# A change to a kernel

A Trainium2 kernel in raw Bass. Each change is traced through the code before it is run; then its result is given, and at the end why.

## The inputs

The reference program's inputs, by name, type and shape:

~~~text
x: float32 [8, 1024, 512]
cond_1024: float32 [8, 512]
L0_cond_Wqkv: float32 [512, 1536]
L0_cond_bqkv: float32 [1536]
L0_cond_Wproj: float32 [512, 512]
L0_cond_bproj: float32 [512]
L0_cond_W1: float32 [512, 2048]
L0_cond_b1: float32 [2048]
L0_cond_W2: float32 [2048, 512]
L0_cond_b2: float32 [512]
L0_cond_Wt: float32 [512, 3072]
L0_cond_bt: float32 [3072]
L0_cond_g1: float32 [512]
L0_cond_be1: float32 [512]
L0_cond_g2: float32 [512]
L0_cond_be2: float32 [512]
L1_cond_w_proj: float32 [1024, 512]
L1_cond_b_proj: float32 [1024]
L1_cond_rms_weight: float32 [512]
~~~

## The kernel

This version passes the check below. Parts that the changes do not touch are left out, as marked.

~~~python
# ... lines 1 to 3 stand in the diff
from concourse import mybir
def build_block(nc, t, out):
    fp32 = mybir.dt.float32
    fp32r = mybir.dt.float32r
    ALU = mybir.AluOpType
    ACT = mybir.ActivationFunctionType
    AX = mybir.AxisListType
    B, L, D = t["x"].shape
    P = 128
    H, HD = 16, 32
# ... lines 14 to 16 left out
    CH = 512
    NCH = L // CH
    TT = CH // P
    NG = H * HD // P
    GH = P // HD
    KT = L // P
    LN_EPS, RMS_EPS, Q_EPS = 1e-5, 1e-6, 1e-5
    SCALE = float(HD) ** -0.5
    ROUND = 12582912.0
    NC = B * NCH
    RAW = 3 * D // 2
    WR = t["w_projT"].shape[1] // P
    BT, GAMMA, BETA, BQK, B1 = 0, (24, 32), (28, 36), 40, 48
    GATE1, GATE1_BIAS, GATE2, GATE2_BIAS, RMS_SCALE, RMS_SHIFT = range(6)
    PARTS = 3 * HD
    ROWS = PARTS + 2
    NU = B * NG * NCH
# ... lines 34 to 54 stand in the diff
        def sem(name):
            return whole.enter_context(nc.semaphore(name))
        def sems(name, n):
            return [sem(f"{name}{i}") for i in range(n)]
        ALIGN, COARSE = 32, 512
        holes = [[-(-nc.sbuf_base // ALIGN) * ALIGN, nc.sbuf_top // ALIGN * ALIGN]]
        class Region:
            def __init__(self, top=False):
                self.spans, self.top = [], top
            def __call__(self, name, shape, dt=fp32, coarse=False):
# ... lines 65 to 73 left out
                if self.top:
                    self.spans.append((at, hole[1]))
                    hole[1] = at
                else:
                    self.spans.append((hole[0], at + size))
                    hole[0] = at + size
                return nc.alloc_sbuf_tensor_at(name, shape, dt, offset=at)
            def close(self):
                cuts = sorted([list(x) for x in self.spans] + [x for x in holes if x[0] < x[1]])
                holes[:] = []
                for lo, hi in cuts:
                    if holes and holes[-1][1] == lo:
                        holes[-1][1] = hi
                    else:
                        holes.append([lo, hi])
        keep = Region()
        ident = keep("ident", [P, P], coarse=True)
        ones = keep("ones", [P, HD])
# ... lines 92 to 120 left out
        siluT = s0("siluT", [P, KD, HD])
# ... lines 122 to 132 left out
        cqT = sq("cqT", [P, KD, HD])
# ... lines 134 to 138 left out
        early = Region(top=True)
        wproj_region = Region(top=True)
        k_stack = [early("k_stack0", [ROWS, GH, L], fp32r)]
        q_stack = [None, early("q_stack1", [ROWS, GH, CH], fp32r)]
        v_group = [early("v_group0", [P, KT, P], coarse=True)]
        q_stack[0] = early("q_stack0", [ROWS, GH, CH], fp32r)
        max_part = early("max_part", [P, N_MAX])
        max_q = early("max_q", [P, GH * TT])
        negmax_hi = early("negmax_hi", [GH * TT, P], fp32r)
        negmax_lo = early("negmax_lo", [GH * TT, P], fp32r)
        probs_own = [early("probs0", [P, GH, CH], coarse=True)]
# ... lines 150 to 154 left out
        k_stack.append(s2("k_stack1", [ROWS, GH, L], fp32r))
        q_stack.append(s2("q_stack2", [ROWS, GH, CH], fp32r))
        probs_own += [s2(f"probs{kt}", [P, GH, CH], coarse=True) for kt in range(1, KT - ROTATING)]
        probs_round = [s2(f"probs_round{i}", [P, GH, CH], coarse=True) for i in range(ROTATING)]
        v_group.append(s2("v_group1", [P, KT, P], coarse=True))
        attn = [s2("attn_other", [P, NG, L]), project_region("attn_last", [P, NG, L])]
        attn_hi = [project_region(f"attn_hi{i}", [P, NG, P], fp32r) for i in range(2)]
        attn_lo = [project_region(f"attn_lo{i}", [P, NG, P], fp32r) for i in range(2)]
# ... lines 163 to 165 left out
        den_inv = project_region("den_inv", [P, CH // HD])
# ... lines 167 to 170 left out
        early.close()
# ... lines 172 to 177 left out
        def piece_buffers(count):
            for n in range(len(w1_hi), len(w1_hi) + count):
                w1_hi.append(s3(f"w1_hi{n}", [P, KD, HB * P], fp32r))
                w1_lo.append(s3(f"w1_lo{n}", [P, KD, HB * P], fp32r))
                w2_hi.append(s3(f"w2_hi{n}", [P, HB, D], fp32r))
                w2_lo.append(s3(f"w2_lo{n}", [P, HB, D], fp32r))
# ... lines 184 to 195 left out
        x1.append(s3("x1_1", [P, TT, D]))
# ... lines 197 to 199 left out
        psum = whole.enter_context(nc.psum_tensor("psum", [P, 8, 512], fp32))
# ... lines 201 to 217 left out
        pe_proj1, act_qk, dve_evict1 = sem("pe_proj1"), sem("act_qk"), sem("dve_evict1")
# ... lines 219 to 225 left out
                                            sem("a_cq"), sem("a_out_bias"))
        a_wproj = sem("a_wproj")
        pe_smax, dve_smax, dve_gather = sem("pe_smax"), sem("dve_smax"), sem("dve_gather")
        dve_neghi = sem("dve_neghi")
        pe_st, act_exp, pe_pv, act_weighted = (sem("pe_st"), sem("act_exp"), sem("pe_pv"),
                                               sem("act_weighted"))
        pe_merged = sem("pe_merged")
        pool_sum, pe_den, dve_turned, dve_recip, dve_spread, dve_attn = (
            sem("pool_sum"), sem("pe_den"), sem("dve_turned"), sem("dve_recip"),
# ... lines 235 to 240 stand in the diff
        a_wr, act_w12, pool_w12 = sems("a_wr", 3), sem("act_w12"), sem("pool_w12")
        a_x1, a_g1b, a_r3, a_y = sems("a_x1", 2), sem("a_gate1_bias"), sem("a_rows3"), sems("a_y", 2)
        a_gr, pool_x1 = sem("a_gated_read"), sem("pool_x1")
        dve_norm2, act_sqrt2, dve_xn2 = sem("dve_norm2"), sem("act_sqrt2"), sem("dve_xn2")
        pe_tr2, dve_full2, act_h2, dve_lo2 = (sem("pe_tr2"), sem("dve_full2"), sem("act_h2"),
                                              sem("dve_lo2"))
        pe_up, act_g, act_ghi, dve_glo, pe_down = (sem("pe_up"), sem("act_g"), sem("act_ghi"),
                                                   sem("dve_glo"), sem("pe_down"))
# ... lines 249 to 273 left out
        def wp_piece(r):
            k, part = divmod(r, WR // KD)
# ... lines 276 to 280 left out
        POOL_STEPS = [(what, POOL_ORDER[i - 1:i] == "-") for i, what in enumerate(POOL_ORDER)
# ... lines 282 to 284 left out
        MERGED = [to for _, to in PAIRS.values()]
        LAST_SUMS = [kt for kt in SUMS if kt not in MERGED]
        def sums_done(u, kt):
            return len(SUMS) * u + (LAST_SUMS if u == NU - 2 else SUMS).index(kt) + 1
        def sp_stage1(sp):
# ... lines 290 to 314 left out
            for c in range(NC):
                b, half = divmod(c, NCH)
                for j in range(2 * KD):
                    n = c * 2 * KD + j
                    sp.wait_ge(act_qk, n + 1)
                    sp.wait_ge(dve_evict1, c * 12 + j + 1)
# ... lines 321 to 350 left out
                for i in range(TT):
                    n = c * TT + i
                    at = half * CH + i * P
                    sp.wait_ge(dve_evict1, c * 12 + 8 + i + 1)
# ... lines 355 to 364 left out
        def load_xT_part(sp, c, k):
            b, half = divmod(c, NCH)
# ... lines 367 to 369 left out
        def load_x_part(sp, c, i):
            b, half = divmod(c, NCH)
# ... lines 372 to 383 left out
        def x_chunk(c):
            b, half = divmod(c, NCH)
# ... lines 386 to 434 left out
        def load_keys(sp, G, parts=(0, 1, 2)):
            b, g = divmod(G, NG)
            at = D + g * P
            for n in parts:
                part = n % 2
                sp.dma_start(
                    k_stack[G % 2][n * HD:(n + 1) * HD, :, :].bitcast(fp32),
                    qk_dram[b, part, at:at + P, :].rearrange("(h d) t -> d h t", h=GH)
                ).then_inc(a_k[G % 2], 16)
        def load_values(sp, G):
            b, g = divmod(G, NG)
# ... lines 446 to 448 left out
        def load_q(sp, u):
            G, h = divmod(u, NCH)
            b, g = divmod(G, NG)
            for n, part in enumerate((0, 0, 1)):
                sp.dma_start(
                    q_stack[u % 3][n * HD:(n + 1) * HD, :, :].bitcast(fp32),
                    qk_dram[b, part, g * P:(g + 1) * P, h * CH:(h + 1) * CH]
                    .rearrange("(h d) t -> d h t", h=GH)).then_inc(a_q[u % 3], 16)
        def send_max(sp, u):
            sp.wait_ge(dve_neghi, u + 1)
            sp.wait_ge(dve_smax, ring_of_send(u) + 1)
            if u >= 3:
                sp.wait_ge(pe_st, (u - 2) * 32)
            for n, m in enumerate((negmax_hi, negmax_lo)):
                sp.dma_start(q_stack[u % 3][PARTS + n:PARTS + n + 1, :, :].bitcast(fp32),
                             m[:, :].bitcast(fp32)).then_inc(a_m[u % 3], 16)
        def ring_of_send(u):
            if u == 0:
                return N_MAX
            return N_MAX * (u + 1) + u
# ... lines 469 to 477 left out
        def pe_norm_rows(pe, half, n):
            if half == 0:
                pe.wait_ge(act_silu, 1)
                pe.wait_ge(a_wt[(0, 2)[n]], 16)
                bank = MM[2 + n]
            else:
# ... lines 484 to 488 left out
                bank = SIDE
            for k in range(KD):
                i = pe.matmul(psum[k * HD:(k + 1) * HD, bank, :], siluT[:, k, :],
# ... lines 492 to 512 left out
        def pe_side_work(pe, step):
# ... lines 514 to 518 left out
            elif k in (2, 3):
# ... lines 520 to 522 left out
                for kk in range(KD):
                    i = pe.matmul(psum[kk * HD:(kk + 1) * HD, (SIDE, TR[0])[half], :], siluT[:, kk, :],
# ... lines 525 to 538 left out
                i.then_inc(pe_side, 1)
            elif k == 43:
                for n in range(2):
                    if n == 0:
                        pe.wait_ge(side_free, 6)
                    for kk in range(KD):
                        i = pe.matmul(psum[kk * HD:(kk + 1) * HD, (SIDE, TR[0])[n], :], cqT[:, kk, :],
                                      wp[:, kk, n * D:(n + 1) * D], start=True, stop=True)
                    i.then_inc(pe_side, 1)
# ... lines 548 to 553 stand in the diff
                return
            at.n += 1
            G = u // NCH
            h, rest = divmod(n, TT * NCH)
            i, kh = divmod(rest, NCH)
# ... lines 559 to 574 stand in the diff
            for n in range(2):
                pe_norm_rows(pe, 0, n)
            pe.wait_ge(pool_const, 2)
            pe_norm_vectors(pe, 0)
            for f in range(KD):
                pe_features(pe, f)
            def early():
                if at.n < N_MAX + LEAD:
                    pe_maximum(pe, at)
            pe_first_products(pe)
            for c in range(NC):
                hi, lo = hT[c % 2]
                last = c == NC - 1
                for j in range(3 * KD):
# ... lines 589 to 592 left out
                    if n >= len(MM):
                        pe.wait_ge(dve_evict1, n - len(MM) + 1)
# ... lines 595 to 605 left out
                        if last and j == 2 * KD:
                            pe_send_max(pe, at, 0)
                        cut = slice((j - 2 * KD) * P, (j - 2 * KD + 1) * P)
                        terms = [(hi[:, k, cut], lo[:, k, cut], wqkv_hi[:, k, 2 * D:3 * D],
                                  wqkv_lo[:, k, 2 * D:3 * D]) for k in range(KD)]
                    if last and 1 <= j <= KD:
                        early()
                    if n >= len(MM):
                        three_pass(pe, psum[:, bank1(n), :], terms,
# ... lines 615 to 620 stand in the diff
            for k in range(KD):
                pe.wait_ge(act_feat, k + 1)
                pe.wait_ge(dve_lo, k + 1)
                pe.wait_ge(act_wsplit, k + 1)
                pe.wait_ge(pool_wsplit, k + 1)
                for j in range(len(MM)):
                    cut = slice(j * P, (j + 1) * P)
                    left, right, out = wqkv_hi[:, k, cut], hi[:, k, :], psum[:, bank1(j), :]
# ... lines 629 to 633 left out
        def act_stage1(act):
# ... lines 635 to 647 left out
            for c in range(NC):
                last = c == NC - 1
                if last:
                    act.wait_ge(a_wproj, 16)
                    act.wait_ge(side_free, 8)
                    act.activation(wproj_hi[:, :, :], probs_own[0][:, :, :],
                                   ACT.Copy).then_inc(act_wprojhi, 1)
# ... lines 655 to 672 left out
            act.activation(exp_probe[:, :], ones[:, 0:1], ACT.Exp)
# ... lines 674 to 679 left out
        def act_norm_rows(act, half, n):
# ... lines 681 to 683 left out
            act.activation(ln_rows[:, n, :], psum[:, SIDE if half else MM[2 + n], :],
                           ACT.Copy).then_inc(act_rows, 1)
        def act_split_wqkv(act, n, k):
            act.wait_ge(a_wraw[k], 16 * (n + 1))
            act.activation(wqkv_hi[:, k, n * RAW:(n + 1) * RAW], wqkv_raw[k][:, :],
                           ACT.Copy).then_inc(act_wsplit, 1)
# ... lines 690 to 721 left out
        def dve_normalise(dve):
            dve.wait_ge(act_sqrt1, 1)
            for i in range(TT):
                s = dve.tensor_scalar(xn[:, i, :], x_in[:, i, :], moments[:, i, 0:1],
                                      inv_std[:, i:i + 1], ALU.subtract, ALU.mult)
# ... lines 727 to 758 left out
        def dve_feature(dve, c, f):
# ... lines 760 to 772 left out
            if c:
                dve.tensor_tensor(h_full[n % 2][:, :], xT_bufs[c % 2][:, f, :], spread[:, 0:CH],
                                  ALU.subtract).then_inc(dve_centred, 1)
# ... lines 776 to 782 left out
        def dve_feature_lo(dve, c, f):
# ... lines 784 to 788 left out
            dve.scalar_tensor_tensor(hT[c % 2][1][:, f, :], h_full[n % 2][:, :],
                                     ln_shift[:, 0, f, b:b + 1],
                                     hT[c % 2][0][:, f, :].bitcast(fp32), ALU.add,
                                     ALU.subtract).then_inc(dve_lo, 1)
        def dve_fold_rows(dve, out, bias, n, bank=SIDE):
            for k in range(KD):
                if k:
                    dve.wait_ge(dve_part, n * (KD - 1) + k)
                i = dve.tensor_tensor(out, psum[k * HD:k * HD + B, bank, :], out if k else bias,
                                      ALU.add)
                i.then_inc(dve_part if k < KD - 1 else side_free, 1)
        def dve_side_work(dve, step):
# ... lines 801 to 835 left out
            elif k is not None and 12 <= k < 12 + 3 * WR:
                r, part = divmod(k - 12, 3)
                o, i = wq_tmp[r % 2], wp_piece(r)
                n = 12 + 5 * r
                if part == 0:
# ... lines 841 to 844 left out
                    dve.tensor_scalar(o[:, :], o[:, :], ROUND, -1.0, ALU.subtract,
# ... lines 846 to 850 left out
                else:
                    dve.wait_ge(dve_side, n + 3)
                    dve.tensor_tensor(o[:, :], o[:, :], i, ALU.subtract).then_inc(dve_side, 1)
                    dve.wait_ge(dve_side, n + 4)
                    dve.tensor_tensor(i, i, o[:, :], ALU.add).then_inc(dve_side, 1)
            elif k == 36:
# ... lines 857 to 873 left out
                dve.tensor_scalar(cq_tmp[:, :], cq_tmp[:, :], ROUND, -128.0, ALU.subtract,
# ... lines 875 to 879 left out
                dve.tensor_tensor(cq_tmp[:, :], cq_tmp[:, :], cq[:, :],
                                  ALU.subtract).then_inc(dve_side, 1)
# ... lines 882 to 896 left out
                dve.wait_ge(side_free, 8)
                dve.scalar_tensor_tensor(emb[:, 0, :], emb[:, 0, :], 1.0, out_bias[:, 2, :],
                                         ALU.add, ALU.mult).then_inc(dve_rows, 3)
        def dve_maximum(dve, at):
            u, n = divmod(at.n, N_MAX)
            if u >= NU:
                return
            at.n += 1
# ... lines 905 to 911 stand in the diff
                dve.wait_ge(dve_smax, at.turn)
                if u:
                    dve.wait_ge(pe_smax, ring_of_send(u - 1) + 1)
                dve.tensor_reduce(max_q[:, :],
                                  max_part[:, :].rearrange("p (n k) -> p n k", k=NCH), axis=AX.X,
                                  op=ALU.max).then_inc(dve_gather, 1)
        def dve_send_max(dve, at, u):
# ... lines 919 to 925 stand in the diff
            dve.scalar_tensor_tensor(negmax_lo[:, :], psum[0:GH * TT, bank, 0:P], -1.0,
                                     negmax_hi[:, :].bitcast(fp32), ALU.mult,
                                     ALU.subtract).then_inc(dve_smax, 1)
            at.turn += 1
        def dve_stage1(dve, at):
            dve.wait_ge(pool_const, 2)
            dve.tensor_reduce(fold[:, :], ident[:, :].rearrange("p (k b) -> p b k", b=HD)[:, 0:B, :],
                              axis=AX.X, op=ALU.add).then_inc(dve_fold, 1)
# ... lines 934 to 944 left out
            def early(count):
                for _ in range(count):
                    if at.n < N_MAX + LEAD:
                        dve_maximum(dve, at)
            for c in range(NC):
                last = c == NC - 1
                for j in range(2 * KD):
                    n = c * 2 * KD + j
                    if last and j:
                        early(KD + 1 if j <= KD else KD)
# ... lines 955 to 958 left out
                    dve.scalar_tensor_tensor(o[:, 1, :], psum[:, bank1(c * 12 + j), :],
                                             cols[:, BQK + j:BQK + j + 1],
                                             o[:, 0, :].bitcast(fp32), ALU.add,
                                             ALU.subtract).then_inc(dve_evict1, 1)
# ... lines 963 to 970 left out
                for i in range(TT):
                    n = c * TT + i
                    if last:
                        early(KD)
                    dve.wait_ge(pe_proj1, c * 12 + 8 + i + 1)
                    if n == 0:
                        dve.wait_ge(a_bv, 16)
                    if n >= 3:
# ... lines 979 to 984 stand in the diff
            pool.affine_select(out=ident[:, :], in_=ident[:, :], compare_op=ALU.not_equal,
                               fill=1.0, base=0, pattern=[[-1, P]],
                               channel_multiplier=1).then_inc(pool_const, 1)
            pool.memset(siluT[:, :, :], 0.0).then_inc(pool_pad, 1)
            pool.memset(ones[:, :], 1.0).then_inc(pool_const, 1)
            for n in range(2):
                for k in range(KD):
                    pool.wait_ge(act_wsplit, n * KD + k + 1)
                    cut = slice(n * RAW, (n + 1) * RAW)
                    pool.tensor_tensor(wqkv_lo[:, k, cut], wqkv_raw[k][:, :],
                                       wqkv_hi[:, k, cut].bitcast(fp32),
                                       ALU.subtract).then_inc(pool_wsplit, 1)
# ... lines 997 to 1004 left out
            pool.memset(k_stack[0][PARTS:ROWS, :, :].bitcast(fp32), 1.0).then_inc(pool_ones, 1)
# ... lines 1006 to 1008 left out
            pool.tensor_tensor(wproj_lo[:, :, :], probs_own[0][:, :, :],
                               wproj_hi[:, :, :].bitcast(fp32),
                               ALU.subtract).then_inc(pool_wprojlo, 1)
        def sp_attention(sp):
# ... lines 1013 to 1017 left out
            for u in range(NU - 1):
                G, half = divmod(u, NCH)
                b = u // PER_B
                tile = u - PROJ_LAG
# ... lines 1022 to 1028 left out
                if u % PER_B == 2 and b:
                    if b >= 2:
                        sp.wait_ge(dve_gated, 8 * (b - 1))
                    load_gates(sp, b)
                values = 0
                for what in ORDER:
# ... lines 1035 to 1049 left out
        def store_gated(sp, n):
            b, i = divmod(n, KT)
            sp.wait_ge(dve_gated, n + 1)
            sp.dma_start(gated_dram[b, i * P:(i + 1) * P, :],
                         gated[n % 2][:, :]).then_inc(a_gated[n % 2], 16)
        def pe_score(pe, u, kt, h):
            G = u // NCH
            n = (u * KT + kt) * GH + h
# ... lines 1058 to 1062 left out
            else:
                pe.wait_ge(dve_evict1, NC * 12 - 4 + n)
            pe.matmul(psum[:, ST[n % 3], :], k_stack[G % 2][0:ROWS, h, kt * P:(kt + 1) * P],
                      q_stack[u % 3][0:ROWS, h, :], start=True, stop=True).then_inc(pe_st, 1)
        def pe_values(pe, u, kt):
            G = u // NCH
            pe.wait_ge(act_exp, (u * KT + kt + 1) * GH)
            if kt == 0:
                pe.wait_ge(a_vg[G % 2], 16 * (G // 2 + 1))
                if u:
                    pe.wait_ge(act_weighted, u)
                else:
                    pe.wait_ge(dve_evict1, NC * 12)
            for h in range(GH):
                i = pe.matmul(psum[h * HD:(h + 1) * HD, PV_BANK, :],
                              v_group[G % 2][:, kt, h * HD:(h + 1) * HD],
# ... lines 1079 to 1098 stand in the diff
            left, right = ((hi, wproj_hi), (hi, wproj_lo), (lo, wproj_hi))[kind]
            i = pe.matmul(psum[:, bank, :], left[:, k, :], right[:, k, :], start=m == 0,
                          stop=m == 3 * KD - 1)
            if m == 3 * KD - 1:
                i.then_inc(pe_proj2, 1)
        def pe_project(pe, n, bank):
            for m in range(3 * KD):
                pe_project_product(pe, n, bank, m)
        def pe_attention(pe, at):
            for u in range(NU - 1):
                scores, values, products = 0, 0, 0
                for what in ORDER:
                    if what == "s":
                        pe_score(pe, u, *divmod(scores, GH))
                        scores += 1
                    elif what == "m":
                        pe_maximum(pe, at)
                    elif what == "!":
                        pe_send_max(pe, at, u + 1)
                    elif what == "V":
                        if values >= PV_LAG:
                            pe_values(pe, u, values - PV_LAG)
                        elif u:
                            pe_values(pe, u - 1, values - PV_LAG + KT)
                        values += 1
# ... lines 1124 to 1132 stand in the diff
            if b < B - 1:
                act.wait_ge(dve_attn, PER_B * (b + 1))
            else:
                act.wait_ge(dve_attn, NU - 1 if i < KT // 2 else NU)
            if n >= 2:
# ... lines 1138 to 1143 stand in the diff
                act.wait_ge(dve_attn, u - 1)
            act.activation(weighted[u % 2][:, :], psum[:, PV_BANK, :],
                           ACT.Copy).then_inc(act_weighted, 1)
        def act_wait_for_stage1(act, kt):
            if kt == 0:
                act.wait_ge(pool_wprojlo, 1)
            elif kt == 1:
                act.wait_ge(pe_proj1, NC * 12)
            elif kt == 4:
                act.wait_ge(dve_evict1, NC * 12)
# ... lines 1154 to 1156 left out
        def act_wait_for_buffer(act, u, kt):
# ... lines 1158 to 1164 left out
            else:
                act.wait_ge(pe_pv, KT * (u - 1) + kt + 1)
                if kt % 2 and u == NU - 1:
                    act.wait_ge(pe_merged, MERGED.index(kt) + 1)
# ... lines 1169 to 1172 left out
        def act_exponential(act, u, kt, h):
# ... lines 1174 to 1177 left out
            n = (u * KT + kt) * GH + h
            act.wait_ge(pe_st, n + 1)
            act.activation(probs(u, kt)[:, h, :], psum[:, ST[n % 3], :],
                           ACT.Exp, scale=SCALE).then_inc(act_exp, 1)
        def act_attention(act):
            for u in range(NU - 1):
                tile = u - PROJ_LAG
                scores = 0
                for what in ORDER:
                    if what == "s":
                        act_exponential(act, u, *divmod(scores, GH))
                        scores += 1
                    elif what == "w" and u:
# ... lines 1191 to 1200 stand in the diff
                dve.wait_ge(dve_evict1, NC * 12)
                for i in range(3):
                    dve.wait_ge(a_qk[i], 16 * ((NC * 8 + 2 - i) // 3))
                    dve.wait_ge(a_v[i], 16 * ((NC * 4 + 2 - i) // 3))
            dve.wait_ge(pe_den, u + 1)
            if u:
                dve.wait_ge(dve_recip, u)
            dve.transpose(den_turned[:, :], psum[:, den_bank(u), :]).then_inc(dve_turned, 1)
        def dve_recip_columns(dve, u):
# ... lines 1210 to 1212 left out
            dve.reciprocal(den_inv[:, :], den_turned[:, :].rearrange("p (n q) -> p n q", q=HD)
                           [:, :, 0]).then_inc(dve_recip, 1)
        def dve_spread_columns(dve, u):
            dve.wait_ge(dve_recip, u + 1)
            dve.transpose(psum[:, den_bank(u), :].rearrange("p (n q) -> p n q", q=HD),
                          den_inv[:, :].unsqueeze(2).to_broadcast([P, CH // HD, HD])
                          ).then_inc(dve_spread, 1)
        def dve_normalise_attention(dve, u):
            G, half = divmod(u, NCH)
            b, g = divmod(G, NG)
            dve.wait_ge(dve_spread, u + 1)
# ... lines 1224 to 1230 stand in the diff
            b = n // KT
            dve.wait_ge(pe_proj2, n + 1)
            if n % KT == 0:
                dve.wait_ge(a_g[b % 2], 16 * (b // 2 + 1))
            if n >= 2:
# ... lines 1236 to 1241 stand in the diff
                    if what == "m":
                        dve_maximum(dve, at)
# ... lines 1244 to 1250 stand in the diff
                        dve_recip_columns(dve, u - 1)
                    elif what == "p" and u:
# ... lines 1253 to 1263 stand in the diff
        def pool_pair(pool, u, which):
            of, to = PAIRS[which]
            pool.wait_ge(act_exp, (u * KT + to + 1) * GH)
            pool.wait_ge(pe_pv, KT * u + to + 1)
            pool.dma_start(out=probs(u, to)[:, :, :], in_=probs(u, of)[:, :, :],
                           accum_op=ALU.add).then_inc(a_pair[which], 16)
        def pool_add(pool, u, kt):
            total = probs(u, KT - ROTATING)
            first = kt == SUMS[0]
            if first:
                pool.wait_ge(act_exp, (u * KT + KT - ROTATING + 1) * GH)
# ... lines 1275 to 1279 left out
            else:
                pool.wait_ge(act_exp, (u * KT + kt + 1) * GH)
            pool.tensor_tensor(total[:, :, :], total[:, :, :], probs(u, kt)[:, :, :],
                               ALU.add).then_inc(pool_sum, 1)
        def pool_attention(pool):
# ... lines 1285 to 1287 left out
            pool.memset(k_stack[1][PARTS:ROWS, :, :].bitcast(fp32), 1.0).then_inc(pool_ones, 1)
            pool.wait_ge(pe_proj1, NC * 12)
            pool.wait_ge(dve_evict1, NC * 12)
            for i in range(3):
                pool.wait_ge(a_qk[i], 16 * ((NC * 8 + 2 - i) // 3))
                pool.wait_ge(a_v[i], 16 * ((NC * 4 + 2 - i) // 3))
            pool.wait_ge(pool_ones, 2)
            for u in range(NU - 1):
                for what, before in POOL_STEPS:
                    v = u - before
                    if v < 0:
# ... lines 1299 to 1314 stand in the diff
            at = n * HB
            if which == 0:
                return (raw[:, :].rearrange("p (a b) -> p a b", a=KD),
                        t["W1"].rearrange("(k p) m -> p k m", p=P)[:, :, at * P:(at + HB) * P],
                        w1_hi[n], w1_lo[n])
            return (raw[:, :].rearrange("p (a b) -> p a b", a=HB),
                    t["W2"].rearrange("(k p) m -> p k m", p=P)[:, at:at + HB, :],
                    w2_hi[n], w2_lo[n])
# ... lines 1323 to 1328 left out
        def act_weights(act, m):
            view, _, hi, _ = weight_view(m)
            act.wait_ge(a_wr[m % 3], 16 * (m // 3 + 1))
            act.activation(hi[:, :, :], view, ACT.Copy).then_inc(act_w12, 1)
        def pool_weights(pool, m):
# ... lines 1334 to 1336 left out
            pool.tensor_tensor(lo[:, :, :], view, hi[:, :, :].bitcast(fp32),
                               ALU.subtract).then_inc(pool_w12, 1)
        def load_x1(sp, c):
            b, half = divmod(c, NCH)
# ... lines 1341 to 1343 left out
        def load_gated(sp, c):
            b, half = divmod(c, NCH)
# ... lines 1346 to 1367 left out
        def sp_tail(sp):
            for tile in range(LEFT[0] - 1, LEFT[4]):
# ... lines 1370 to 1372 left out
            sp.wait_ge(pe_proj2, LEFT[4])
            load_rows3(sp, 0)
            loaded = 3
            for n, tile in enumerate(LEFT[4:], 4):
                store_gated(sp, tile)
                if n in (4, 5, 7, 9):
                    load_weights(sp, loaded)
                    loaded += 1
            return TAIL_SPLITS, loaded
        def pe_merged_denominators(pe, n):
            u = NU - 2
            if n == 0:
# ... lines 1385 to 1396 stand in the diff
                              probs(NU - 1, kt)[:, h, :], start=kt == 0, stop=kt == LAST)
            if kt == LAST:
                i.then_inc(pe_den, 1)
        def pe_tail(pe):
            u = NU - 1
            scores, values, merged, dens, products = 0, 0, 0, 0, 0
            for what in LAST_ORDER:
                if what == "s":
                    pe_score(pe, u, *divmod(scores, GH))
# ... lines 1406 to 1417 left out
                elif what == "d":
                    pe_last_denominators(pe, dens)
                    dens += 1
                elif what == "J":
                    n, m = divmod(products, 3 * KD)
                    if m == 0:
                        pe_wait_left_bank(pe, n)
                    pe_project_product(pe, LEFT[n], left_bank(LEFT[n]), m)
                    products += 1
            for n, tile in enumerate(LEFT[4:], 4):
                pe_wait_left_bank(pe, n)
                pe_project(pe, tile, left_bank(tile))
                if n in (5, 7):
                    pe_transpose_h(pe, 0, (n - 5, n - 4))
# ... lines 1432 to 1437 stand in the diff
                pe.wait_ge(dve_gated, LEFT[n - 3] + 1)
        def act_tail(act):
            u = NU - 1
            scores, values = 0, 0
            for what in LAST_ORDER:
                if what == "s":
                    act_exponential(act, u, *divmod(scores, GH))
                    scores += 1
                    if scores in (3, 14, 24, 32):
                        act_project(act, LEFT[1 + (3, 14, 24, 32).index(scores)])
# ... lines 1448 to 1452 left out
            act_project(act, LEFT[5])
# ... lines 1454 to 1457 left out
            act.wait_ge(dve_gated, LEFT[2])
            act_weights(act, 0)
            act_weights(act, 1)
            act_project(act, LEFT[6])
            act_weights(act, 2)
            act_project(act, LEFT[7])
            act_transpose_h(act, 0, (0, 1))
            act_project(act, LEFT[8])
            act_project(act, LEFT[9])
            act_transpose_h(act, 0, (2, 3))
            for m in range(3, TAIL_SPLITS):
                act_weights(act, m)
            return TAIL_SPLITS
        def dve_tail(dve):
            def normalise(v):
                dve_turn(dve, v)
                dve_recip_columns(dve, v)
                dve_spread_columns(dve, v)
# ... lines 1476 to 1482 stand in the diff
            gate(2)
            dve_moments_mlp(dve, 0)
            dve_rows_mlp(dve, 0)
            gate(3)
            normalise(NU - 1)
            gate(4)
            gate(5)
            dve_transpose_h(dve, 0, (0, 1))
# ... lines 1491 to 1498 left out
        def pool_residual_part(pool, c, k):
            what, half = divmod(k, 2)
# ... lines 1501 to 1512 left out
        def pool_tail(pool):
            pool_project(pool, LEFT[1])
            for what, before in POOL_STEPS:
                if before and int(what) not in MERGED:
# ... lines 1517 to 1519 left out
            pool_project(pool, LEFT[2])
            pool_residual_part(pool, 0, 2)
            pool_residual_part(pool, 0, 3)
            for n in (3, 4, 5):
                pool_project(pool, LEFT[n])
            pool.wait_ge(pe_den, NU)
            pool.wait_ge(act_weighted, NU)
            for m in range(3):
                pool_weights(pool, m)
                pool_project(pool, LEFT[6 + m])
            pool_project(pool, LEFT[9])
# ... lines 1531 to 1533 left out
        def sp_mlp(sp, done, loaded):
            for c in range(NC + 1):
                b, half = divmod(c, NCH)
# ... lines 1537 to 1568 left out
        def store_y(sp, c, n):
            b, half = divmod(c, NCH)
# ... lines 1571 to 1587 left out
        def pe_up_tile(pe, c, i):
            piece, at = divmod(i, HB)
# ... lines 1590 to 1596 left out
            elif n == 0:
                pe.wait_ge(act_weighted, NU)
                pe.wait_ge(dve_attn, NU)
            elif n == 1:
                pe.wait_ge(dve_gated, B * KT - 1)
# ... lines 1602 to 1606 left out
        def pe_down_tile(pe, c, i):
            piece, at = divmod(i, HB)
# ... lines 1609 to 1613 left out
            for m in range(TT):
                if i == 0:
                    if c:
                        pe.wait_ge(dve_y2, (c - 1) * TT + m + 1)
                    elif m == 0:
                        pe.wait_ge(dve_gated, B * KT)
                pe_down_products(pe, n, m).then_inc(pe_down, 1)
        def pe_down_products(pe, n, m):
            i = n % KM
            piece, at = divmod(i, HB)
# ... lines 1624 to 1660 left out
        def act_transpose_h(act, c, blocks):
            for f in blocks:
# ... lines 1663 to 1666 left out
                act.activation(h_hi[:, f, :], work[f % 2][:, :], ACT.Copy).then_inc(act_h2, 1)
# ... lines 1668 to 1703 left out
        def act_mlp(act, done):
            for c in range(NC + 1):
                if 0 < c < NC:
                    act_transpose_h(act, c, range(KD))
                if c < NC:
                    for i in range(KM):
                        if c == 0 and done < 2 * NPC:
                            if done == NPC:
                                act.wait_ge(dve_gated, B * KT)
                                act.wait_ge(pe_proj2, B * KT)
# ... lines 1714 to 1743 left out
        def dve_rows_mlp(dve, c):
# ... lines 1745 to 1748 left out
            for i in range(TT):
                s = dve.tensor_scalar(xn_mlp[:, i, :], x_tile[:, i, :], moments2[:, i, 0:1],
                                      inv_std2[:, i:i + 1], ALU.subtract, ALU.mult)
            s.then_inc(dve_xn2, 1)
        def dve_transpose_h(dve, c, blocks):
# ... lines 1754 to 1768 left out
            for f in blocks:
# ... lines 1770 to 1772 left out
                dve.tensor_tensor(h_lo[:, f, :], work[f % 2][:, :], h_hi[:, f, :].bitcast(fp32),
                                  ALU.subtract).then_inc(dve_lo2, 1)
        def dve_up_tile(dve, c, i):
# ... lines 1776 to 1779 left out
            dve.tensor_tensor(g_parts[n % 3][:, 1, :], g_full[n % 2][:, :],
                              g_parts[n % 3][:, 0, :].bitcast(fp32),
                              ALU.subtract).then_inc(dve_glo, 1)
# ... lines 1783 to 1867 left out
        def pool_mlp(pool, done):
            for c in range(NC + 1):
                if c < NC:
                    for i in range(KM):
                        if c == 0 and done < 2 * NPC:
                            if done == NPC:
                                pool.wait_ge(dve_gated, B * KT)
                                pool.wait_ge(pe_proj2, B * KT)
# ... lines 1876 to 1933 left out
def kernel(**inputs):
    import concourse.bacc as bacc
    from concourse.bass_utils import run_bass_kernel_spmd
# ... lines 1937 to 1957 left out
~~~

## The check

Each version is built for the chip and then run in the instruction-level simulator with its race detector on. The run must end, and the outputs must be finite and agree with the reference within bounds. A version can fail by a data race, a semaphore race, a deadlock, NaN or inf, wrong values, a read of memory that it has not written, or a refusal by the build. The simulator fills memory that was never written with NaN and refuses most reads of bytes that still belong to an earlier tile.

## Change 1, to the kernel above

~~~diff
--- before.py
+++ after.py
@@ -1,3 +1,4 @@
+import collections
 import numpy as np
 from contextlib import ExitStack
 import concourse.bass as bass
@@ -34,21 +35,22 @@
     NGRP = B * NG
     PER_B = NG * NCH
     N_MAX = GH * TT * NCH
-    ORDER = ("smmssmsmVgVwmmsssmmVmsmsmsmasmsVsmsmmssmsVV!ss"
-             "msmsmsmsmsVtrDpVsssnmmsmsjjjmjjmjjsmjmmsjjmsjmj")
-    POOL_ORDER = "-1-3A-7Bl56"
+    ORDER = ("ssgmmmssmsmawVVsslmmsmmsVmsmsmsmsmsmsVV!ssmsmsm"
+             "smmsmsmtsrpmsVDVVjsjnsmmjjmsjjmjjsmmjsmssmjsmjj")
+    POOL_ORDER = "-6-3A-7B51"
     LAST = KT - 1
     LEAD = N_MAX - ORDER.split("!")[0].count("m")
     PV_LAG = 2
     ROTATING = 4
     PAIRS = {"A": (0, 1), "B": (2, 3)}
     PROJ_LAG = PER_B + 1
+    EARLY = N_MAX + 1 + LEAD
     LAST_ORDER = ("sss" + "J" * 12 + "sVVee" + "sJsJsJsJVdD" + "sJsJsJsJVd" * 6 + "J" * 8 + "Vd")
     LEFT = list(range(NU - 1 - PROJ_LAG, B * KT))
     HB = 2
     NPC = KM // HB
     TR, SIDE, MM = (0, 1), 2, (3, 4, 5, 6, 7)
-    SMAX, ST, PV_BANK, DEN_BANK = (0, 1, 2), (3, 4, 5), 6, 7
+    SMAX, ST, PV_BANK, SPARE = (0, 1, 2), (3, 4, 5), 6, 7
     ACC, TR2, UP = (0, 1, 2, 3), (4, 5), (6, 7)
     whole = ExitStack()
     with whole:
@@ -235,6 +237,7 @@
             sem("dve_spread"), sem("dve_attn"))
         act_ahi, pool_alo, pe_proj2, dve_gated = (sem("act_ahi"), sem("pool_alo"),
                                                   sem("pe_proj2"), sem("dve_gated"))
+        act_hicopy, dve_alo = sem("act_hi_copy"), sem("dve_alo")
         a_k, a_q, a_m, a_vg = sems("a_k", 2), sems("a_q", 3), sems("a_m", 3), sems("a_vg", 2)
         a_gated, a_g = sems("a_gated", 2), sems("a_g", 2)
         a_pair = {"A": sem("a_pair01"), "B": sem("a_pair23")}
@@ -548,6 +551,37 @@
         class Place:
             def __init__(self):
                 self.n, self.turn = 0, 0
+        def bank_plan():
+            turns = [(SMAX[n % 3], dve_smax, n - 2) for n in range(EARLY)]
+            dens, products, copies = {}, {}, {}
+            free = collections.deque((turns[n][0], dve_smax, n + 1)
+                                     for n in range(EARLY - 3, EARLY))
+            free.append((SPARE, dve_evict1, NC * 12))
+            maxima = N_MAX + LEAD
+            for u in range(NU - 1):
+                tile = u - PROJ_LAG
+                for what in ORDER:
+                    if what == "!" or what == "m" and maxima < NU * N_MAX:
+                        turns.append(free.popleft())
+                        free.append((turns[-1][0], dve_smax, len(turns)))
+                        maxima += what == "m"
+                    elif what == "D" and u:
+                        dens[u - 1] = free.popleft()
+                    elif what == "n" and u:
+                        free.append((dens[u - 1][0], dve_attn, u))
+                    elif what == "j" and tile >= 0 and tile not in products:
+                        products[tile] = free.popleft()
+                    elif what == "g" and tile >= 1:
+                        free.append((products[tile - 1][0], dve_gated, tile))
+                    elif what == "a" and tile >= 0:
+                        copies[tile] = free.popleft()
+                    elif what == "l" and tile >= 0:
+                        free.append((copies[tile][0], dve_alo, tile + 1))
+            return turns, dens, products, copies
+        TURNS, DENS, PRODUCTS, COPIES = bank_plan()
+        TAIL_DEN = PRODUCTS[LEFT[0] - 1][0]
+        LAST_DEN, *LEFT_BANKS = [bank for bank in (*SMAX, SPARE) if bank != TAIL_DEN]
+        LEFT_BANKS.append(TAIL_DEN)
         def pe_maximum(pe, at):
             u, n = divmod(at.n, N_MAX)
             if u >= NU:
@@ -559,16 +593,18 @@
             if n == 0:
                 pe.wait_ge(a_q[u % 3], 48 * (u // 3 + 1))
                 pe.wait_ge(a_k[G % 2], 48 * (G // 2 + 1))
-            if at.turn >= 3:
-                pe.wait_ge(dve_smax, at.turn - 2)
-            pe.matmul(psum[:, SMAX[at.turn % 3], :], q_stack[u % 3][0:PARTS, h, i * P:(i + 1) * P],
+            bank, freed, count = TURNS[at.turn]
+            if count > 0:
+                pe.wait_ge(freed, count)
+            pe.matmul(psum[:, bank, :], q_stack[u % 3][0:PARTS, h, i * P:(i + 1) * P],
                       k_stack[G % 2][0:PARTS, h, kh * CH:(kh + 1) * CH], start=True,
                       stop=True).then_inc(pe_smax, 1)
             at.turn += 1
         def pe_send_max(pe, at, u):
-            pe.wait_ge(dve_smax, at.turn - 2)
+            bank, freed, count = TURNS[at.turn]
+            pe.wait_ge(freed, count)
             pe.wait_ge(dve_gather, u + 1)
-            pe.transpose(psum[0:GH * TT, SMAX[at.turn % 3], 0:P], max_q[:, :],
+            pe.transpose(psum[0:GH * TT, bank, 0:P], max_q[:, :],
                          ident[:, :]).then_inc(pe_smax, 1)
             at.turn += 1
         def pe_stage1(pe, at):
@@ -615,6 +651,8 @@
                                    early if last and j else None).then_inc(pe_proj1, 1)
                     if j < 2 * KD:
                         pe_side_work(pe, side_step(c, j))
+            while at.n < N_MAX + LEAD:
+                pe_maximum(pe, at)
         def pe_first_products(pe):
             hi, lo = hT[0]
             pe.wait_ge(act_rows, 2)
@@ -905,7 +943,7 @@
             dve.wait_ge(pe_smax, at.turn + 1)
             if n == 0 and u:
                 dve.wait_ge(dve_gather, u)
-            dve.reduce_max(max_part[:, n:n + 1], psum[:, SMAX[at.turn % 3], :],
+            dve.reduce_max(max_part[:, n:n + 1], psum[:, TURNS[at.turn][0], :],
                            AX.X).then_inc(dve_smax, 1)
             at.turn += 1
             if n == N_MAX - 1:
@@ -919,7 +957,7 @@
             dve.wait_ge(pe_smax, at.turn + 1)
             if u:
                 dve.wait_ge(a_m[(u - 1) % 3], 32 * ((u - 1) // 3 + 1))
-            bank = SMAX[at.turn % 3]
+            bank = TURNS[at.turn][0]
             dve.tensor_scalar(negmax_hi[:, :], psum[0:GH * TT, bank, 0:P], -1.0, None,
                               ALU.mult).then_inc(dve_neghi, 1)
             dve.wait_ge(dve_neghi, u + 1)
@@ -979,6 +1017,7 @@
                         dve.wait_ge(a_v[n % 3], 16 * (n // 3))
                     dve.tensor_tensor(v_out[n % 3][:, :], psum[:, bank1(c * 12 + 8 + i), :],
                                       bv[:, :], ALU.add).then_inc(dve_evict1, 1)
+            early(N_MAX + LEAD - at.n)
         def pool_stage1(pool):
             pool.memset(ident[:, :], 0.0).then_inc(pool_const, 1)
             pool.wait_ge(pool_const, 1)
@@ -1079,20 +1118,24 @@
                               probs(u, kt)[:, h, :], start=kt == 0, stop=kt == LAST)
             i.then_inc(pe_pv, 1)
         def pe_denominators(pe, u):
-            if u - PROJ_LAG >= 0:
-                pe.wait_ge(dve_gated, u - PROJ_LAG + 1)
-            elif u:
-                pe.wait_ge(dve_attn, u)
+            if u == NU - 2:
+                bank = TAIL_DEN
+            else:
+                bank, freed, count = DENS[u]
+                pe.wait_ge(freed, count)
             pe.wait_ge(pool_sum, sums_done(u, (LAST_SUMS if u == NU - 2 else SUMS)[-1]))
             for h in range(GH):
-                i = pe.matmul(psum[h * HD:(h + 1) * HD, DEN_BANK, :], ones[:, :],
+                i = pe.matmul(psum[h * HD:(h + 1) * HD, bank, :], ones[:, :],
                               probs(u, KT - ROTATING)[:, h, :], start=u < NU - 2, stop=True)
             i.then_inc(pe_den, 1)
         def pe_project_product(pe, n, bank, m):
             hi, lo = attn_hi[n % 2], attn_lo[n % 2]
             if m == 0:
                 pe.wait_ge(act_ahi, n + 1)
-                pe.wait_ge(pool_alo, n + 1)
+                if n < LEFT[0]:
+                    pe.wait_ge(dve_alo, n + 1)
+                else:
+                    pe.wait_ge(pool_alo, n - LEFT[0] + 1)
                 if n == 0:
                     pe.wait_ge(pool_wprojlo, 1)
             k, kind = divmod(m, 3)
@@ -1124,9 +1167,10 @@
                     elif what == "D" and u:
                         pe_denominators(pe, u - 1)
                     elif what == "j" and u - PROJ_LAG >= 0:
+                        bank, freed, count = PRODUCTS[u - PROJ_LAG]
                         if products == 0:
-                            pe.wait_ge(dve_attn, u)
-                        pe_project_product(pe, u - PROJ_LAG, DEN_BANK, products)
+                            pe.wait_ge(freed, count)
+                        pe_project_product(pe, u - PROJ_LAG, bank, products)
                         products += 1
         def act_project(act, n):
             b, i = divmod(n, KT)
@@ -1138,6 +1182,12 @@
                 act.wait_ge(pe_proj2, n - 1)
             act.activation(attn_hi[n % 2][:, :, :], attn[b % 2][:, :, i * P:(i + 1) * P],
                            ACT.Copy).then_inc(act_ahi, 1)
+        def act_copy_high(act, n):
+            bank, freed, count = COPIES[n]
+            act.wait_ge(freed, count)
+            act.wait_ge(act_ahi, n + 1)
+            act.activation(psum[:, bank, :], attn_hi[n % 2][:, :, :].bitcast(fp32)
+                           .rearrange("p g t -> p (g t)"), ACT.Copy).then_inc(act_hicopy, 1)
         def act_weigh(act, u):
             act.wait_ge(pe_pv, KT * (u + 1))
             if u >= 2:
@@ -1191,10 +1241,11 @@
                         act_weigh(act, u - 1)
                     elif what == "a" and tile >= 0:
                         act_project(act, tile)
+                        act_copy_high(act, tile)
                         if u == NU - 2:
                             act_project(act, LEFT[0])
         def den_bank(u):
-            return SMAX[0] if u == NU - 1 else DEN_BANK
+            return LAST_DEN if u == NU - 1 else TAIL_DEN if u == NU - 2 else DENS[u][0]
         def dve_turn(dve, u):
             if u == 0:
                 dve.wait_ge(pe_proj1, NC * 12)
@@ -1224,7 +1275,7 @@
             dve.wait_ge(act_weighted, u + 1)
             if u % PER_B == 0 and b >= 2:
                 dve.wait_ge(act_ahi, 8 * (b - 1))
-                dve.wait_ge(pool_alo, 8 * (b - 1))
+                dve.wait_ge(dve_alo, 8 * (b - 1))
             dve.tensor_tensor(attn[b % 2][:, g, half * CH:(half + 1) * CH], weighted[u % 2][:, :],
                               psum[:, den_bank(u), :], ALU.mult).then_inc(dve_attn, 1)
         def dve_gate(dve, n, bank):
@@ -1236,6 +1287,14 @@
                 dve.wait_ge(a_gated[n % 2], 16 * (n // 2))
             dve.tensor_tensor(gated[n % 2][:, :], psum[:, bank, :], gates[b % 2][:, :],
                               ALU.mult).then_inc(dve_gated, 1)
+        def dve_project(dve, n):
+            b, i = divmod(n, KT)
+            dve.wait_ge(act_hicopy, n + 1)
+            if n >= 2:
+                dve.wait_ge(pe_proj2, n - 1)
+            dve.tensor_tensor(attn_lo[n % 2][:, :, :], attn[b % 2][:, :, i * P:(i + 1) * P],
+                              psum[:, COPIES[n][0], :].rearrange("p (g t) -> p g t", g=NG),
+                              ALU.subtract).then_inc(dve_alo, 1)
         def dve_attention(dve, at):
             for u in range(NU - 1):
                 for what in ORDER:
@@ -1244,7 +1303,7 @@
                     elif what == "!":
                         dve_send_max(dve, at, u + 1)
                     elif what == "g" and u - PROJ_LAG >= 1:
-                        dve_gate(dve, u - PROJ_LAG - 1, DEN_BANK)
+                        dve_gate(dve, u - PROJ_LAG - 1, PRODUCTS[u - PROJ_LAG - 1][0])
                     elif what == "t" and u:
                         dve_turn(dve, u - 1)
                     elif what == "r" and u:
@@ -1253,11 +1312,12 @@
                         dve_spread_columns(dve, u - 1)
                     elif what == "n" and u:
                         dve_normalise_attention(dve, u - 1)
+                    elif what == "l" and u - PROJ_LAG >= 0:
+                        dve_project(dve, u - PROJ_LAG)
         def pool_project(pool, n):
             b, i = divmod(n, KT)
             pool.wait_ge(act_ahi, n + 1)
-            if n >= 2:
-                pool.wait_ge(pe_proj2, n - 1)
+            pool.wait_ge(pe_proj2, n - 1)
             pool.tensor_tensor(attn_lo[n % 2][:, :, :], attn[b % 2][:, :, i * P:(i + 1) * P],
                                attn_hi[n % 2][:, :, :].bitcast(fp32),
                                ALU.subtract).then_inc(pool_alo, 1)
@@ -1299,16 +1359,12 @@
                         continue
                     if what in PAIRS:
                         pool_pair(pool, v, what)
-                    elif what == "l":
-                        if u - PROJ_LAG >= 0:
-                            pool_project(pool, u - PROJ_LAG)
-                        if u == NU - 2:
-                            pool_project(pool, LEFT[0])
-                    else:
+                    elif v < NU - 2 or int(what) not in MERGED:
                         pool_add(pool, v, int(what))
+            pool_project(pool, LEFT[0])
         ALL_MAXIMA = ring_of_send(NU - 1) + 1
         def left_bank(n):
-            return (SMAX[1], SMAX[2], DEN_BANK)[(n - LEFT[0]) % 3]
+            return LEFT_BANKS[(n - LEFT[0]) % 3]
         def weight_view(m):
             n, which = divmod(m, 2)
             raw = w_raw[m % 3]
@@ -1385,12 +1441,13 @@
                 pe.wait_ge(dve_gated, LEFT[0])
             pe.wait_ge(a_pair["AB"[n]], 16 * (u + 1))
             for h in range(GH):
-                i = pe.matmul(psum[h * HD:(h + 1) * HD, DEN_BANK, :], ones[:, :],
+                i = pe.matmul(psum[h * HD:(h + 1) * HD, TAIL_DEN, :], ones[:, :],
                               probs(u, MERGED[n])[:, h, :], start=n == 0, stop=False)
             i.then_inc(pe_merged, 1)
         def pe_last_denominators(pe, kt):
             if kt == 0:
                 pe.wait_ge(dve_smax, ALL_MAXIMA)
+                pe.wait_ge(dve_attn, NU - 2)
             pe.wait_ge(act_exp, ((NU - 1) * KT + kt + 1) * GH)
             for h in range(GH):
                 i = pe.matmul(psum[h * HD:(h + 1) * HD, den_bank(NU - 1), :], ones[:, :],
@@ -1432,6 +1489,7 @@
         def pe_wait_left_bank(pe, n):
             if n < 2:
                 pe.wait_ge(dve_smax, ALL_MAXIMA)
+                pe.wait_ge(dve_attn, NU - 2)
             elif n == 2:
                 pe.wait_ge(dve_attn, NU - 1)
             else:
@@ -1476,7 +1534,7 @@
                 dve_normalise_attention(dve, v)
             def gate(n):
                 dve_gate(dve, LEFT[n], left_bank(LEFT[n]))
-            dve_gate(dve, LEFT[0] - 1, DEN_BANK)
+            dve_gate(dve, LEFT[0] - 1, TAIL_DEN)
             gate(0)
             normalise(NU - 2)
             gate(1)
~~~

### Trace

**Step 1. Hunks in order.**
- `import collections` is added.
- `ORDER` and `POOL_ORDER` are rewritten, `EARLY` is added, and `DEN_BANK` becomes `SPARE` (bank 7).
- Semaphores `act_hicopy` and `dve_alo` are added.
- `bank_plan` shares banks 0, 1, 2 and 7 among maxima, denominators, projection products and the new high copies.
- `pe_maximum` and `pe_send_max` use `TURNS`, and both stage 1 ends finish the early maxima.
- DVE reads of maxima and of the sent maxima use `TURNS`.
- `pe_denominators` and the "j" branch take banks and waits from the plan; `pe_project_product` waits for `dve_alo` for tiles below `LEFT[0]`.
- `act_copy_high` and `dve_project` replace Pool for tiles below `LEFT[0]`; Pool counts `pool_alo` from `LEFT[0]`.
- Pool loses "l" and skips merged sums of unit NU-2.
- Tail banks become `TAIL_DEN`, `LAST_DEN` and `LEFT_BANKS`, with `dve_attn` waits added.

**Step 2. Letter counts.** The tail list of ten tiles gives KT = 8, so NU = 8B, N_MAX = 32 and PROJ_LAG = 9. The new `ORDER` has 32 "s", 8 "V", 12 "j" and 32 "m". Fifteen "m" stand before "!", so LEAD = 17 and EARLY = 50: 49 maxima and one send. Stage 1 on DVE runs 5·4 + 4·3 = 32 maxima, then 4·4 = 16, which is 48. The added `early(N_MAX + LEAD - at.n)` does number 49, and the added PE `while` does the same. Turn 49 waits on `dve_smax` 47, which DVE reaches without needing turn 49.

**Step 3. Do plan and machine agree on turn numbers?** Unit 0 adds 15 maxima, then the send for unit 1, so its turn index is 50 + 15 = 65. `ring_of_send(1)` = 64 + 1 = 65. At u = NU-2 exactly 15 maxima remain. The total is 33·NU, and `ALL_MAXIMA` is 32·NU + NU - 1 + 1, which matches.

**Step 4. First bank trips.** `free` starts as (2, smax 48), (0, smax 49), (1, smax 50), (7, evict1 NC·12). Turn 50 takes bank 2 after turn 47 was read. The fourth "m" takes bank 7 only after all stage 1 evictions. `dve_smax` rises once per turn, and in a send only with `negmax_lo`, after both PSUM reads. Counts therefore mean what the plan says.

**Step 5. Can a middle unit block?** Take u ≥ 10 with three banks cycling. "g" appends the product bank, then five "m" leave turns t2 to t5 queued. "a" pops t2, which DVE read before its "l". DVE stops at "l" for `act_hicopy`; ACT needs only t2 and the first five scores. PE's next two maxima take t3 and t4, so nothing waits in a ring.

At "t", DVE waits for `pe_den`, while PE still has s, m, s, V and D to issue. With k the maximum after "p", that maximum takes the bank of turn k-4, D takes k-3, and "j" takes k-2. All were read before "t". "n" then returns the denominator bank with `dve_attn` = u, the value that `dve_normalise_attention(u-1)` produces.

**Step 6. Product and copy release values.** "g" at tile runs `dve_gate(tile-1)`, giving `dve_gated` = tile, as the plan states. "l" gives `dve_alo` = tile + 1, also as stated. Each holder of a bank ends in a DVE increment after its last read, and that read itself waited for the PE or ACT write.

**Step 7. The new copy's operands.** `act.activation(psum[:, bank, :], ...)` writes 4 × 128 = 512 fp32, one 2 KiB bank, in a 4-byte type. The ACT self-dependency has `act.wait_ge(act_ahi, n + 1)`. `dve_project` has one PSUM input and one SBUF input; the Trainium skill's PSUM page allows at most one tensor input from PSUM. Later matmuls on that bank use start=True, so stale bits do not matter.

**Step 8. attn_hi and attn_lo reuse.** ACT overwrites `attn_hi[n%2]` at n + 2 after `pe_proj2`; PE had waited `dve_alo`, which followed `act_hicopy`, so the copy's read is ordered. DVE overwrites `attn_lo[n%2]` after `pe_proj2` reaches n - 1. DVE is a new first writer of `attn_lo`: does stage 1 still own those bytes? `dve_turn(0)` waits `pe_proj1`, `dve_evict1`, `a_qk` and `a_v`, and DVE has followed Pool sums through `pe_den` by u = 9.

For the overwrite of `attn`, unit 8b normalises at iteration 8b + 1, where "l" has already run tile 8(b-1). The wait `dve_alo` ≥ 8(b-1) is met by earlier work.

**Step 9. Removed Pool "l" and the sum order.** Pool per iteration now runs 6, 3 (old unit), A, 7 (old), B, 5, 1. For one unit that is 5, 1, 6, 3, 7. The definition of `SUMS` is left out; `first = kt == SUMS[0]` fits 5 either way. If it follows `POOL_STEPS`, `sums_done(u, 7)` is 5u + 5, the count after the old-unit 7. For NU-2, merged 1 is skipped by `v < NU - 2 or ...`, so the sums are 5, 6, 7 and the total is 5(NU-2) + 3, as `LAST_SUMS` gives.

Liveness: A waits for PE's fourth "V", before which 15 scores are issued, up to kt 3. Buffers 1 and 3 need sums 1 and 3 of the old unit, both earlier on Pool than A. D needs 7, which stands before B. Before D there are 24 scores, the same as in the old string.

**Step 10. Tail.** At the end `TAIL_DEN` holds tile LEFT[0]-1. `pe_merged_denominators` waits `dve_gated` LEFT[0] before writing it. The other three banks last held the last maximum, the last send and the denominator of NU-3. The waits `ALL_MAXIMA` and `dve_attn` NU-2 cover these. `LEFT_BANKS[2]` waits `dve_attn` NU-1. `pool_alo` for LEFT[0] is 1, and `pool_project(pool, LEFT[0])` makes it so at the end of `pool_attention`.

**Step 11. Unseen places.** The SP loop walks `ORDER` in lines left out; five "V" now precede "!" where six did. Whether a load hangs on that sixth "V" cannot be read. The ACT buffer waits are also left out.

**Step 12. Forecast.** No printed line shows a fault. The riskiest new access is ACT's write into a shared PSUM bank, closed by `act.wait_ge(freed, count)` with counts matching DVE's increments. The remaining danger is a hang through the unseen SP loads, or a race if `SUMS` does not follow the new order. A pass is expected.

Verdict before the run: it passes the check (chance of passing: 74 in 100).

### Result

The version passed the check.

## Why change 1 passed

A near version deadlocked:

~~~text
DeadlockException: Deadlock detected!
simulate(): machine quiescent with 16 timeline(s) still parked — deadlock:
  Core 0: DVE waits for PE, PE waits for DVE.
  Core 0: DVE is stuck at I-11890 (EventSemaphore, just before kernel.py:959): pe_smax (Sem158) is 64 and must be >= 65. PE I-24221 (Matmult, kernel.py:607) would add 1, but PE is stuck at it; 2047 more instructions would add to it.
  Core 0: PE is stuck at I-24221 (Matmult, kernel.py:607): dve_gather (Sem160) is 1 and must be >= 2. DVE I-11898 (TensorReduce, kernel.py:951) would add 1, but comes 5 instructions after I-11890, where DVE is stuck; 62 more instructions would add to it.
[cut]
~~~

From that version to this one:

~~~diff
--- before.py
+++ after.py
@@ -652,4 +652,6 @@
                     if j < 2 * KD:
                         pe_side_work(pe, side_step(c, j))
+            while at.n < N_MAX + LEAD:
+                pe_maximum(pe, at)
         def pe_first_products(pe):
             hi, lo = hT[0]
@@ -1016,4 +1018,5 @@
                     dve.tensor_tensor(v_out[n % 3][:, :], psum[:, bank1(c * 12 + 8 + i), :],
                                       bv[:, :], ALU.add).then_inc(dve_evict1, 1)
+            early(N_MAX + LEAD - at.n)
         def pool_stage1(pool):
             pool.memset(ident[:, :], 0.0).then_inc(pool_const, 1)
~~~

The delicate place is the number of maxima run ahead in stage 1. The new `ORDER` has 15 "m" before "!", so `LEAD` is 32 - 15 = 17 and stage 1 must complete 49 maxima. `bank_plan` starts from the same figure through `EARLY` = 50 turns (49 maxima and one send).

The DVE's interleaved calls give only 5·4 + 4·3 + 4·4 = 48. The remaining one comes from `early(N_MAX + LEAD - at.n)` on DVE and from `while at.n < N_MAX + LEAD:` on PE.

The near version lacks both lines. Its 48 maxima, unit 0's send and 15 maxima in unit 0 make 64 turns, which is the `pe_smax` value in the message. "!" then comes after 63 maxima, one short of unit 1's last. PE's transpose waits for `dve_gather` 2. The TensorReduce that would raise it stands five instructions behind DVE's wait for `pe_smax` 65, which that transpose alone would meet next.

The deciding rule comes from the code: each send must follow all 32 maxima of its unit on both queues. Before the change, 17 "m" stood before "!", so the target was 47 and the 48 available calls covered it.

The trace in hindsight. The forecast was right. Step 2 decided it: it counted 48 DVE maxima in stage 1 against 49 needed, and credited the added `early(...)` and the PE `while` with number 49. Step 3 then placed unit 1's send at turn 65. The near run's 64 agrees with the same count less one. Step 11 left open the SP loads, now with five "V" before "!" where six stood, and the ACT buffer waits; step 9 left open the definition of `SUMS`. The pass settles these for the simulator only; nothing was run on a chip.

To carry over. When an order string is changed and a lead is derived from it, recount the fixed early calls on each engine against the new lead, and find the line that makes up any shortfall on both sides of the handshake.
